# A change to a kernel

A Trainium2 kernel in raw Bass. Each change is traced through the code before it is run; then its result is given, and at the end why.

## The inputs

The reference program's inputs, by name, type and shape:

~~~text
x: float32 [3125, 256]
src: int32 [50000]
dst: int32 [50000]
L0_gnn_thetas: float32 [3, 256, 256]
L0_gnn_phis: float32 [3, 256, 256]
L0_gnn_gammas: float32 [3, 256]
L0_gnn_betas: float32 [3, 256]
L0_mix_wq: float32 [256, 256]
L0_mix_bq: float32 [256]
L0_mix_wk: float32 [256, 256]
L0_mix_bk: float32 [256]
L0_mix_wv: float32 [256, 256]
L0_mix_bv: float32 [256]
L0_mix_wo: float32 [256, 256]
L0_mix_bo: float32 [256]
L0_ffn_gamma: float32 [256]
L0_ffn_beta: float32 [256]
L0_ffn_Wr: float32 [256, 8]
L0_ffn_br: float32 [8]
L0_ffn_W1: float32 [8, 256, 512]
L0_ffn_b1: float32 [8, 512]
L0_ffn_W2: float32 [8, 512, 256]
L0_ffn_b2: float32 [8, 256]
~~~

## The kernel

This version passes the check below. Parts that the changes do not touch are left out, as marked.

~~~python
from contextlib import ExitStack
import numpy as np
import concourse.bass as bass
# ... lines 4 to 9 stand in the diff
ACT = mybir.ActivationFunctionType
AX_X = mybir.AxisListType.X
RMAX = bass.bass_isa.ReduceOp.max
P = 128
N = 3125
D = 256
H2 = D // P
NT = -(-N // P)
NP = NT * P
LAST = N - (NT - 1) * P
NE = 50000
EB = 125
NB = NE // EB
CB = 20
NC = NB // CB
SB = 10
NS = NB // SB
LAYERS = 3
# ... lines 28 to 35 stand in the diff
DH = D // HEADS
EXPERTS = 8
HID = 512
EPS = 1e-5
U = 5
def build(nc, t, out):
    ctx = ExitStack()
    with ctx:
        def sb(name, shape, dt=F32):
            return ctx.enter_context(nc.sbuf_tensor(name, shape, dt))
        phase_sems = []
        def sem(name):
            phase_sems.append(nc.alloc_semaphore(name=name))
            return phase_sems[-1]
# ... lines 50 to 54 left out
        def end_phase():
# ... lines 56 to 59 left out
                        pool.sem_clear(s)
# ... lines 61 to 67 stand in the diff
        lo_dram = dram("lo_dram", (NE,), F16)
# ... lines 69 to 74 stand in the diff
        a_rows = [dram(f"a_rows{l}", (ROWS, D)) for l in range(LAYERS)]
        def flat(ap):
            return ap.rearrange("p a b -> p (a b)")
        held = ctx.enter_context(nc.semaphore("held"))
        def hold(eng, semaphore, value):
            eng.wait_ge(semaphore, value)
            eng.sem_inc(held, 1)
        iota = sb("iota", [P, WIN], F16)
        iota_p = sb("iota_p", [P, 1])
        ident = sb("ident", [P, P])
        rowid = sb("rowid", [P, NT], I32)
# ... lines 86 to 94 stand in the diff
            return c2.enter_context(nc.sbuf_tensor(name, shape, dt))
        oh_hi = sb2("oh_hi", [EB, NB, NT], F16)
        dv_e = sb2("dv_e", [EB, NB])
        within = sb2("within", [P, NS, SB + 1, NT])
# ... lines 99 to 101 left out
        with ExitStack() as c1:
            def sb1(name, shape, dt=F32):
                return c1.enter_context(nc.sbuf_tensor(name, shape, dt))
# ... lines 105 to 127 left out
            bin_f = sb1("bin_f", [P, NT])
# ... lines 129 to 131 left out
            zbins = sb1("zbins", [P, BINS])
            picked = sb1("picked", [P, 4, BINS])
# ... lines 134 to 140 stand in the diff
                sem("bins_made"), sem("bins_summed"), sem("earlier_made"), sem("ranks_ready"))
            tq_i = sb1("tq_i", [P, 2, NT], I32)
            tq_f = sb1("tq_f", [P, 2, NT])
            idv = sb1("idv", [P, NT], I32)
# ... lines 145 to 152 stand in the diff
            small_i = sb1("small_i", [1, 2], I32)
            wf = sb1("wf", [1, P])
            loaded, loaded_x = sem("loaded"), sem("loaded_x")
            made = sem("made")
            dve1 = sem("dve1")
            turned, oh_ready, oh_used = sem("turned"), sem("oh_ready"), sem("oh_used")
# ... lines 159 to 165 stand in the diff
                @block.gpsimd
                def _(pool):
                    pool.iota(iota[:], [[1, WIN]], base=0, channel_multiplier=0,
                              allow_small_or_imprecise_dtypes=True).then_inc(made, 1)
# ... lines 170 to 182 left out
                    pool.wait_ge(made, 10)
                    pool.affine_select(out=upto[:], in_=upto[:], compare_op=ALU.is_gt, fill=0.0, base=0,
                                       pattern=[[1, P]], channel_multiplier=-1).then_inc(made, 1)
# ... lines 186 to 196 stand in the diff
                    r = "(g r e) -> r g e"
                    sp.dma_start(src_r[:], t["src"].rearrange(r, g=q4, r=100)).then_inc(loaded, 16)
                    sp.dma_start(dst_r[:], t["dst"].rearrange(r, g=q4, r=100)).then_inc(loaded, 16)
# ... lines 200 to 256 left out
                def _(dve):
                    count = [0]
                    def step(ins, made=None):
                        ins.then_inc(dve1, 1)
                        count[0] += 1
                        dve.wait_ge(dve1, count[0])
                        if made is not None:
                            dve.sem_inc(made, 1)
# ... lines 265 to 269 left out
                    step(dve.tensor_copy(lo_f[:], lo_i[:]), columns_made)
# ... lines 271 to 276 stand in the diff
                    step(dve.tensor_copy(hi_e[:], ps[1][0:EB, 0:NB]))
# ... lines 278 to 283 stand in the diff
                            dve.tensor_tensor(
                                oh_lo[i][:], iota[0:EB, 0:P].unsqueeze(1).broadcast_to([EB, CB, P]),
# ... lines 286 to 289 left out
                    step(dve.tensor_scalar(ge[:], node_f[:], float(MID), None, ALU.is_ge))
# ... lines 291 to 302 stand in the diff
                    step(ins)
# ... lines 304 to 317 left out
                    for g in range(-(-NT // 4)):
                        m = min(4, NT - 4 * g)
                        dve.wait_ge(ranks_ready, g + 1)
                        for h in range(4 * g, 4 * g + m):
                            ins = dve.tensor_tensor(picked[:, h % 4, :], ps[g][:, (h % 4) * BINS:(h % 4 + 1) * BINS],
# ... lines 323 to 329 left out
                    step(dve.tensor_copy(q_h[:], tq_f[:, 1, :]))
# ... lines 331 to 350 stand in the diff
                    step(dve.tensor_copy(small[:, 0:1], small_i[:, 1:2]))
# ... lines 352 to 360 stand in the diff
                return c3.enter_context(nc.sbuf_tensor(name, shape, dt))
# ... lines 362 to 377 left out
            tab_i = sb3("tab_i", [P, WIN], I32)
            gnum_i = sb3("gnum_i", [WIN // 4, 4], I32)
            gnum = sb3("gnum", [WIN // 4, 4])
            tcmp = sb3("tcmp", [WIN // 4, 4, NT - 1])
# ... lines 382 to 387 stand in the diff
            made2, dve2 = sem("made2"), sem("dve2")
# ... lines 389 to 392 left out
            win_done, win_read = sem("win_done"), sem("win_read")
# ... lines 394 to 401 left out
                    step(c, c % 2, c + 2 < NC, c + 3 < NC)
# ... lines 403 to 409 stand in the diff
                                       pattern=[[1, EB]], channel_multiplier=-1).then_inc(made2, 1)
                    pool.memset(pad_row[:], 0.0).then_inc(made2, 1)
                    pool.wait_ge(made2, 4)
                    pool.iota(pad_row[:, :, D:D + 1].bitcast(I32).rearrange("p a o -> p (a o)"), [[P, 2]], base=N,
                              channel_multiplier=1).then_inc(made2, 1)
# ... lines 415 to 421 left out
                def _(sp):
                    windows = sp.value_load(nwin[0:1, 0:1], min_val=1, max_val=NW)
                    with sp.Fori(0, windows) as w:
                        with sp.Fori(0, NC // 2) as j:
                            for i in range(2):
                                hold(sp, lot_ready, w * NC + 2 * j + i + 1)
                                sp.dma_start(lo_bc[i][:], lo_dram[bass.ds((2 * j + i) * (CB * EB), CB * EB)]
                                             .partition_broadcast(P)).then_inc(lo_loaded[i], 16)
                        hold(sp, table_made, w + 1)
                        sp.dma_start(table_dram[bass.ds(w, 1)].rearrange("o p g -> (o p) g"), tab_i[:]
# ... lines 432 to 438 stand in the diff
                        pe.wait_ge(lot_ready, cc + 3)
# ... lines 440 to 450 left out
                    def before(cc, c, i, qd):
                        pe.wait_ge(eq_masked, cc * QD + qd + 1)
                        for b in range(4 * qd, 4 * qd + 4):
                            r = ps[2 + 2 * i + b // 10][0:EB, (b % 10) * 2 * NT:(b % 10) * 2 * NT + NT]
                            rhs = oh_hi[:, bass.ds(c * CB + b, 1), :].rearrange("e a b -> e (a b)")
                            mm = pe.matmul(r, eqm[qd % 2][:, b % 4, :], rhs, start=False,
                                           stop=b % 10 == 9, skip_group_check=True)
# ... lines 458 to 463 stand in the diff
                            pairs(cc, i, 0)
# ... lines 465 to 485 left out
                        pe.matmul(ps[7][:, 0:WIN], zero2[:, 0:P], zero2[:, 0:WIN], start=True, stop=False,
                                  skip_group_check=True)
                        front(w * NC, 0, 0, lambda qd: None)
                        front(w * NC + 1, 1, 1, lambda qd: None)
# ... lines 490 to 495 stand in the diff
                    some = EXPERTS * NT // PADS
# ... lines 497 to 506 left out
                        def step(c, i, fronts, loads):
                            cc = w * NC + c
                            act.wait_ge(gq_ready, cc + 1)
                            for hb in range(2):
                                b0, b1 = (0, 12) if hb == 0 else (12, CB)
                                for b in range(b0, b1):
                                    ins = act.activation(far[hb][:, b - b0, :], iota[0:EB, 0:P], ACT.Abs,
                                                         bias=gq[i][:, b, 1:2], scale=-1.0)
                                ins.then_inc(far_ready, 1)
                                act.wait_ge(far_ready, cc * 2 + hb + 1)
                                act.wait_ge(hot_used, cc * CB + hot0 - 2 * CB + b1)
                                act.activation(ohq[i][:, b0:b1, :], far[hb][:, 0:b1 - b0, :], ACT.Relu, bias=1.0,
                                               scale=-1.0).then_inc(ohq_ready, 1)
                        chunk_steps(act, step)
                @block.vector
                def _(dve):
                    count = [0]
                    def step1(ins):
                        ins.then_inc(dve2, 1)
                        count[0] += 1
                        dve.wait_ge(dve2, count[0])
                    windows = dve.value_load(nwin[0:1, 0:1], min_val=1, max_val=NW)
                    dve.sem_inc(lot_ready, 2)
                    dve.sem_inc(r_read, 2)
                    dve.sem_inc(hot_used, hot0)
# ... lines 532 to 538 stand in the diff
                    with dve.Fori(0, windows) as w:
                        def one_hots(c, i):
                            cc = w * NC + c
                            for h in range(CB // SB):
                                one = bass.ds(c * (CB // SB) + h, 1)
                                ins = dve.scalar_tensor_tensor(
# ... lines 545 to 560 left out
                        def pick(cc, c, i):
                            dve.wait_ge(r_ready, cc + 1)
                            for hb in range(2):
                                c0 = bass.ds(c * CB + hb * (CB // 2), CB // 2)
                                ins = dve.tensor_tensor(
# ... lines 566 to 574 left out
                        def step(c, i, fronts, loads):
                            cc = w * NC + c
                            dve.wait_ge(gq_ready, cc + 1)
                            for qd in range(QD):
                                if fronts:
# ... lines 580 to 586 stand in the diff
                                one_hots(c + 3, 1 - i)
                            if fronts:
                                dve.wait_ge(ohq_ready, cc * 2 + 2)
                                pick(cc + 2, c + 2, i)
                        for c in range(3):
                            one_hots(c, c % 2)
                            if c < 2:
                                for qd in range(QD):
                                    mask(w * NC + c, qd)
# ... lines 596 to 602 stand in the diff
                        dve.wait_ge(table_chain, w * 2 + 1)
                        dve.tensor_reduce(tsum[:], tcmp[:], AX_X, ALU.add).then_inc(table_chain, 1)
                        dve.wait_ge(table_chain, w * 2 + 2)
# ... lines 606 to 611 stand in the diff
        c4 = ExitStack()
        ctx.callback(c4.close)
        def sb4(name, shape, dt=F32):
            return c4.enter_context(nc.sbuf_tensor(name, shape, dt))
        cR = ExitStack()
        ctx.callback(cR.close)
        def sbr(name, shape, dt=F32):
            return cR.enter_context(nc.sbuf_tensor(name, shape, dt, side="right"))
# ... lines 620 to 627 left out
        tab = sbr("tab", [P, WIN], I32)
# ... lines 629 to 634 stand in the diff
# ... lines 635 to 641 left out
        def flat(ap):
            return ap.rearrange("p a b -> p (a b)")
# ... lines 644 to 707 left out
        def sb5(name, shape, dt=F32):
            return c5.enter_context(nc.sbuf_tensor(name, shape, dt, side="right"))
        QC = 400
        NQ = NP // QC
# ... lines 712 to 723 left out
        q_pos = sb5("q_pos", [P, H2, QC])
# ... lines 725 to 733 stand in the diff
        var_ready, std_ready = sem("var_ready"), sem("std_ready")
        LOADS3 = 16 * (10 + 2 * LAYERS)
        with ExitStack() as c6:
            def sb6(name, shape, dt=F32):
                return c6.enter_context(nc.sbuf_tensor(name, shape, dt, side="right"))
# ... lines 739 to 864 left out
        class Attention:
# ... lines 866 to 971 left out
            def divide(self, dve, i, g, again):
                n = i * H2 + g
                dve.wait_ge(self.nd_ready, n + 1)
                if again:
                    dve.wait_ge(self.o_ready, i * H2)
                dve.tensor_scalar(den[:, g, :], ps[3 + 2 * g][:, 0:QC], 1e-6, None, ALU.add).then_inc(self.den_set, 1)
                dve.wait_ge(self.den_set, 2 * n + 1)
                dve.reciprocal(den[:, g, :], den[:, g, :]).then_inc(self.den_set, 1)
# ... lines 980 to 993 stand in the diff
            else:
                nodes = ProjectNodes(l, apply_norm)
            with nc.Block() as block:
                @block.tensor
                def _(pe):
# ... lines 999 to 1023 stand in the diff
                            bass.IndirectOffsetOnAxis(ap=tab[:, s:s + 1].bitcast(U32), axis=0)
                        ).then_inc(landed[s % K], 16)
                    pool.sem_inc(idx_set, 2 * FIXED)
                    with pool.Fori(0, windows) as w:
# ... lines 1028 to 1030 left out
                        with pool.Fori(done, steps) as c:
                            gc = w * (WIN // K) + c
                            for h in range(2):
# ... lines 1034 to 1037 left out
                                for k in range(HK):
# ... lines 1039 to 1041 left out
                                    ).then_inc(landed[h * HK + k], 16)
# ... lines 1043 to 1084 stand in the diff
                st = [sbr(f"st{k}", [P, D]) for k in range(U)]
# ... lines 1086 to 1138 left out
                    def step(ins):
                        ins.then_inc(dve5, 1)
                        count[0] += 1
                        dve.wait_ge(dve5, count[0])
# ... lines 1143 to 1212 left out
        def sb9(name, shape, dt=F32):
            return c9.enter_context(nc.sbuf_tensor(name, shape, dt, side="right"))
# ... lines 1215 to 1382 left out
                    def step(ins):
                        ins.then_inc(dve6, 1)
                        made[0] += 1
                        dve.wait_ge(dve6, made[0])
# ... lines 1387 to 1554 left out
                    def step(j, k):
                        load(j + 4, k)
# ... lines 1557 to 1570 left out
                    def step(j, k):
                        for i in range(2):
                            n = pool.value_load(before_i[0:1, i, bass.ds(j, 1)], min_val=0, max_val=JOBS)
                            hold(pool, added[i], n * 16 + 16 * SUMS[i])
                        hold(pool, y_done, j + 1)
                        pool.indirect_dma_start(
                            acc, bass.IndirectOffsetOnAxis(ap=yid[k][:].bitcast(U32), axis=0), yo[k][:], None,
                            compute_op=ALU.add).then_inc(added[k], 16)
# ... lines 1579 to 1623 left out
                    def step(j, k):
                        act.wait_ge(h_turned, j + 1)
                        past(act, y_ready, j - 1)
                        act.copy(flat(ht[k][:]), ps[4 + k][:, 0:HID]).then_inc(ht_ready, 1)
                        gelu(j + 2, k)
# ... lines 1629 to 1690 left out
~~~

## The check

Each version is built for the chip and then run in the instruction-level simulator with its race detector on. The run must end, and the outputs must be finite and agree with the reference within bounds. A version can fail by a data race, a semaphore race, a deadlock, NaN or inf, wrong values, a read of memory that it has not written, or a refusal by the build. The simulator fills memory that was never written with NaN and refuses most reads of bytes that still belong to an earlier tile.

## Change 1, to the kernel above

~~~diff
--- before.py
+++ after.py
@@ -4,6 +4,7 @@
 from concourse import mybir
 F32 = mybir.dt.float32
 F16 = mybir.dt.float16
+BF16 = mybir.dt.bfloat16
 I32 = mybir.dt.int32
 U32 = mybir.dt.uint32
 ALU = mybir.AluOpType
@@ -28,8 +29,14 @@
 MID = NP // 2
 ROWS = NP + 1
 K = 8
-WIN = 56 * K
-NW = -(-(NE + NE // P + 2 * NT) // WIN)
+WIN = 64 * K
+HU = 4
+KP = 8
+HOT = HU * P - 1
+HC0 = NT * KP
+HS = HC0 // K
+FIXED = 57
+NW = -(-(NE + NE // P + 2 * NT + HC0) // WIN)
 NEG = -3.0e38
 DEGCAP = 4095
 HEADS = 8
@@ -61,7 +68,8 @@
             for s in phase_sems:
                 nc.release_semaphore(s)
             phase_sems.clear()
-        ps = [ctx.enter_context(nc.psum_tensor(f"bank{i}", [P, 512], F32)) for i in range(8)]
+        banks = ctx.enter_context(nc.psum_tensor("bank", [P, 8 * 512], F32))
+        ps = [banks[:, i * 512:(i + 1) * 512] for i in range(8)]
         def dram(name, shape, dt=F32):
             return nc.dram_tensor(name, shape, dt).ap()
         x_perm = dram("x_perm", (NP, D + 1))
@@ -69,6 +77,7 @@
         key_dram = dram("key_dram", (P, NT))
         table_dram = dram("table_dram", (NW, P, WIN), I32)
         tile_dram = dram("tile_dram", (NW, WIN), I32)
+        hot_dram = dram("hot_dram", (NW, HC0, P), F16)
         XROW = D + 4
         xb_dram = dram("xb_dram", ((EXPERTS * NT + 1) * P, XROW))
         acc = dram("acc", (N + 2 * P, D))
@@ -86,9 +95,13 @@
         nodeid = sb("nodeid", [P, NT], I32)
         xin = sb("xin", [P, NT, D + 1])
         nwin = sb("nwin", [1, 1], I32)
-        nstep = sb("nstep", [1, P], I32)
+        nstep = sb("nstep", [1, NW], I32)
+        nloop = sb("nloop", [1, NW], I32)
+        gone = sb("gone", [1, NW], I32)
+        after = sb("after", [1, NW], I32)
         slotbase = sb("slotbase", [P, NT + 1])
         gam, bet = sb("gam", [P, H2]), sb("bet", [P, H2])
+        hot_on = sb("hot_on", [P, 1])
         c2 = ExitStack()
         ctx.callback(c2.close)
         def sb2(name, shape, dt=F32):
@@ -134,7 +147,22 @@
             nbase = sb1("nbase", [P, NT])
             deg = sb1("deg", [P, NT])
             warm = sb1("warm", [P, 1])
+            batch_top = sb1("batch_top", [100, q4])
+            batch_no = sb1("batch_no", [100, q4], I32)
+            batch_f = sb1("batch_f", [100, q4])
+            cold_from = sb1("cold_from", [P, 1])
+            cold_all = sb1("cold_all", [P, 1])
+            cold_at = sb1("cold_at", [1, 1])
+            blocks = sb1("blocks", [1, NS])
+            block_of = sb1("block_of", [1, 2])
+            where = sb1("where", [1, 2], I32)
+            lead = sb1("lead", [P, NT])
+            cold = sb1("cold", [P, NT])
+            cold_slots = sb1("cold_slots", [P, 1])
+            own_base = sb1("own_base", [P, NT])
+            cold_ready, cold_done = sem("cold_ready"), sem("cold_done")
             iota_i = sb1("iota_i", [P, NT], I32)
+            blocks_i = sb1("blocks_i", [1, NS], I32)
             node_f = sb1("node_f", [P, NT])
             rank = sb1("rank", [P, NT])
             bins_made, bins_summed, earlier_made, ranks_ready = (
@@ -145,8 +173,9 @@
             ge = sb1("ge", [P, NT])
             idf = sb1("idf", [P, NT])
             sel3 = sb1("sel3", [P, NT, NT])
-            tmax = sb1("tmax", [P, NT])
-            tmax_all = sb1("tmax_all", [P, NT])
+            sel4 = sb1("sel4", [P, NT, NT])
+            tmax = sb1("tmax", [P, 2, NT])
+            tmax_all = sb1("tmax_all", [P, 2, NT])
             zeros25 = sb1("zeros25", [P, NT])
             steps_f = sb1("steps_f", [1, P])
             small = sb1("small", [1, 4])
@@ -159,7 +188,7 @@
             hist_ready, hist_used = sem("hist_ready"), sem("hist_used")
             lo_stored = sem("lo_stored")
             tmax_ready, tmax_done = sem("tmax_ready"), sem("tmax_done")
-            n_consts = 16
+            n_consts = 19
             pad_cleared, lo_made = sem("pad_cleared"), sem("lo_made")
             columns_made = sem("columns_made")
             with nc.Block() as block:
@@ -186,11 +215,16 @@
                     pool.memset(not_first_c[:], 1.0).then_inc(made, 1)
                     pool.memset(zbins[:], 0.0).then_inc(made, 1)
                     pool.memset(chunk_sum[:], 0.0).then_inc(made, 1)
-                    pool.wait_ge(made, 14)
+                    pool.iota(batch_no[:], [[100, q4]], base=0, channel_multiplier=1).then_inc(made, 1)
+                    pool.iota(blocks_i[:], [[SB, NS]], base=SB, channel_multiplier=0).then_inc(made, 1)
+                    pool.memset(cold_from[:], -float(NB)).then_inc(made, 1)
+                    pool.wait_ge(made, 17)
                     pool.memset(not_first_c[:, :, 0:1], 0.0).then_inc(made, 1)
                     pool.memset(within[:, :, 0, :], 0.0).then_inc(made, 1)
+                    pool.wait_ge(cold_ready, 1)
+                    pool.partition_all_reduce(cold_all[:], cold_from[:], P, RMAX).then_inc(cold_done, 1)
                     pool.wait_ge(tmax_ready, 1)
-                    pool.partition_all_reduce(tmax_all[:], tmax[:], P, RMAX).then_inc(tmax_done, 1)
+                    pool.partition_all_reduce(flat(tmax_all[:]), flat(tmax[:]), P, RMAX).then_inc(tmax_done, 1)
                     pool.wait_ge(loaded_x, 32)
                 @block.sync
                 def _(sp):
@@ -271,6 +305,7 @@
                     step(dve.tensor_copy(hi_f[:], hi_i[:]), columns_made)
                     step(dve.tensor_scalar(dv_g[:], dst_r[:], float(MID), None, ALU.is_ge))
                     step(dve.scalar_tensor_tensor(dv_f[:], dst_r[:], float(MID), dv_g[:], ALU.subtract, ALU.add), columns_made)
+                    step(dve.tensor_reduce(batch_top[:], dv_f[:], AX_X, ALU.max))
                     dve.wait_ge(turned, 3)
                     dve.tensor_copy(lo_e[:], ps[0][0:EB, 0:NB])
                     dve.tensor_copy(dv_e[:], ps[2][0:EB, 0:NB])
@@ -278,6 +313,12 @@
                     dve.wait_ge(made, n_consts)
                     step(dve.tensor_tensor(oh_hi[:], iota[0:EB, 0:NT].unsqueeze(1).broadcast_to([EB, NB, NT]),
                                            hi_e[:].unsqueeze(2).broadcast_to([EB, NB, NT]), ALU.is_equal))
+                    step(dve.tensor_copy(batch_f[:], batch_no[:]))
+                    step(dve.tensor_scalar(batch_top[:], batch_top[:], float(HOT - MID), float(NB), ALU.is_lt, ALU.mult))
+                    step(dve.tensor_tensor(batch_f[:], batch_f[:], batch_top[:], ALU.add))
+                    step(dve.tensor_reduce(batch_top[:, 0:1], batch_f[:], AX_X, ALU.min))
+                    step(dve.tensor_scalar(cold_from[0:100, :], batch_top[:, 0:1], -1.0, -float(NB), ALU.mult, ALU.max))
+                    dve.sem_inc(cold_ready, 1)
                     with dve.Fori(0, NC // 2) as j:
                         for i in range(2):
                             dve.wait_ge(hist_used, 2 * j + i + 1)
@@ -291,12 +332,27 @@
                     step(dve.tensor_tensor(idf[:], node_f[:], ge[:], ALU.add))
                     step(dve.tensor_copy(idv[:], idf[:]))
                     dve.tensor_copy(xin[:, :, D:D + 1].bitcast(I32), idv[:].unsqueeze(2))
+                    dve.wait_ge(cold_done, 1)
+                    step(dve.tensor_scalar(cold_at[:], cold_all[0:1, :], -1.0, None, ALU.mult))
+                    dve.tensor_copy(blocks[:], blocks_i[:])
+                    step(dve.memset(block_of[:], 0.0))
+                    step(dve.tensor_scalar(blocks[:, 0:NS - 1], blocks[:, 0:NS - 1], cold_at[:, 0:1], None, ALU.is_le))
+                    step(dve.tensor_reduce(block_of[:, 0:1], blocks[:, 0:NS - 1], AX_X, ALU.add))
+                    step(dve.tensor_tensor(block_of[:, 1:2], block_of[:, 0:1], cold_at[:], ALU.add))
+                    step(dve.tensor_copy(where[:], block_of[:]))
                     dve.wait_ge(hist_used, NC + 2)
                     step(dve.tensor_copy(chunk_sum[:, :, 1:NS + 1], within[:, :, SB, :].rearrange("p s t -> p t s")))
                     step(dve.tensor_tensor_scan(flat(chunk_pre[:]), flat(not_first_c[:]), flat(chunk_sum[:]), 0.0,
                                                 ALU.mult, ALU.add))
                     dve.tensor_copy(deg[:], chunk_pre[:, :, NS])
-                    step(dve.tensor_scalar(bin_f[:], chunk_pre[:, :, NS], float(BINS - 1), None, ALU.min))
+                    block = dve.value_load(where[0:1, 0:1], min_val=0, max_val=NS - 1)
+                    entry = dve.value_load(where[0:1, 1:2], min_val=0, max_val=NS * (SB + 1) - 1)
+                    step(dve.tensor_tensor(lead[:], chunk_pre[:, :, bass.ds(block, 1)].rearrange("p t o -> p (t o)"),
+                                           within[:].rearrange("p s b t -> p (s b) t")[:, bass.ds(entry, 1), :]
+                                           .rearrange("p o t -> p (o t)"), ALU.add))
+                    step(dve.tensor_scalar(lead[:], lead[:], float(KP), None, ALU.min))
+                    step(dve.tensor_tensor(cold[:], deg[:], lead[:], ALU.subtract))
+                    step(dve.tensor_scalar(bin_f[:], cold[:], float(BINS - 1), None, ALU.min))
                     for h in range(NT):
                         ins = dve.tensor_scalar(bins[:, h % U, h // U, :], iota[:, 0:BINS], bin_f[:, h:h + 1], None,
                                                 ALU.is_equal)
@@ -331,20 +387,30 @@
                     shape = [P, NT, NT]
                     step(dve.tensor_tensor(sel3[:], iota[:, 0:NT].unsqueeze(2).broadcast_to(shape),
                                            tq_f[:, 0, :].unsqueeze(1).broadcast_to(shape), ALU.is_equal))
-                    step(dve.tensor_tensor(sel3[:], sel3[:], deg[:].unsqueeze(1).broadcast_to(shape), ALU.mult))
-                    step(dve.tensor_reduce(tmax[:], sel3[:], AX_X, ALU.max))
+                    for i, count_of in enumerate((cold, deg)):
+                        step(dve.tensor_tensor(sel4[:], sel3[:], count_of[:].unsqueeze(1).broadcast_to(shape), ALU.mult))
+                        step(dve.tensor_reduce(tmax[:, i, :], sel4[:], AX_X, ALU.max))
                     dve.sem_inc(tmax_ready, 1)
                     dve.wait_ge(tmax_done, 1)
+                    step(dve.tensor_reduce(cold_slots[:], tmax_all[:, 0, :], AX_X, ALU.add))
+                    step(dve.tensor_scalar(hot_on[:], cold_slots[:], float(WIN - HC0), None, ALU.is_le))
+                    step(dve.tensor_tensor(tmax_all[:, 0, :], tmax_all[:, 0, :], tmax_all[:, 1, :], ALU.subtract))
+                    step(dve.scalar_tensor_tensor(tmax_all[:, 0, :], tmax_all[:, 0, :], hot_on[:, 0:1], tmax_all[:, 1, :],
+                                                  ALU.mult, ALU.add))
                     step(dve.memset(slotbase[:, 0:1], 0.0))
-                    step(dve.tensor_tensor_scan(slotbase[:, 1:NT + 1], tmax_all[:], zeros25[:], 0.0, ALU.add, ALU.add))
+                    step(dve.tensor_tensor_scan(slotbase[:, 1:NT + 1], tmax_all[:, 0, :], zeros25[:], 0.0, ALU.add, ALU.add))
+                    step(dve.tensor_scalar(own_base[:], iota[:, 0:NT], 1.0, float(KP), ALU.add, ALU.mult))
+                    step(dve.scalar_tensor_tensor(own_base[:], own_base[:], hot_on[:, 0:1], slotbase[:, 0:NT], ALU.mult, ALU.add))
                     step(dve.tensor_tensor(sel3[:], iota[:, 0:NT].unsqueeze(1).broadcast_to(shape),
                                            tq_f[:, 0, :].unsqueeze(2).broadcast_to(shape), ALU.is_equal))
-                    step(dve.tensor_tensor(sel3[:], sel3[:], slotbase[:, 0:NT].unsqueeze(1).broadcast_to(shape), ALU.mult))
+                    step(dve.tensor_tensor(sel3[:], sel3[:], own_base[:].unsqueeze(1).broadcast_to(shape), ALU.mult))
                     step(dve.tensor_reduce(nbase[:], sel3[:], AX_X, ALU.add))
+                    step(dve.tensor_scalar(lead[:], lead[:], hot_on[:, 0:1], None, ALU.mult))
+                    step(dve.tensor_tensor(nbase[:], nbase[:], lead[:], ALU.subtract))
                     dve.tensor_tensor(chunk_base[:], chunk_pre[:, :, 0:NS].rearrange("p t s -> p s t"),
                                       nbase[:].unsqueeze(1).broadcast_to([P, NS, NT]), ALU.add)
                     spw = WIN // K
-                    step(dve.tensor_scalar(small[:, 0:1], slotbase[0:1, NT:NT + 1], float(K - 1), None, ALU.add))
+                    step(dve.tensor_scalar(small[:, 0:1], slotbase[0:1, NT:NT + 1], float(HC0 + K - 1), None, ALU.add))
                     step(dve.tensor_copy(small_i[:, 0:1], small[:, 0:1]))
                     step(dve.tensor_scalar(small_i[:, 1:2], small_i[:, 0:1], K.bit_length() - 1, None,
                                            ALU.logical_shift_right))
@@ -352,9 +418,17 @@
                     step(dve.tensor_scalar(steps_f[:], wf[:], small[:, 0:1], None, ALU.is_lt))
                     step(dve.tensor_reduce(small[:, 1:2], steps_f[:], AX_X, ALU.add))
                     step(dve.tensor_copy(nwin[:], small[:, 1:2]))
+                    step(dve.tensor_scalar(small[:, 1:2], small[:, 1:2], -1.0, None, ALU.add))
+                    step(dve.tensor_scalar(steps_f[:], wf[:], 1.0 / (WIN // K), 1.0, ALU.mult, ALU.add))
+                    step(dve.tensor_scalar(after[:], steps_f[:, 0:NW], small[:, 1:2], None, ALU.min))
+                    step(dve.tensor_scalar(gone[:], wf[:, 0:NW], float(-HS), 0.0, ALU.add, ALU.max))
+                    step(dve.memset(gone[:, 0:1], FIXED - HS))
                     step(dve.tensor_scalar(wf[:], wf[:], small[:, 0:1], -1.0, ALU.subtract, ALU.mult))
                     step(dve.tensor_scalar(wf[:], wf[:], 1.0, float(spw), ALU.max, ALU.min))
-                    step(dve.tensor_copy(nstep[:], wf[:]))
+                    step(dve.tensor_scalar(wf[:, 0:1], wf[:, 0:1], float(FIXED + 1), None, ALU.max))
+                    step(dve.tensor_copy(nstep[:], wf[:, 0:NW]))
+                    step(dve.tensor_scalar(wf[:, 0:1], wf[:, 0:1], -float(FIXED), None, ALU.add))
+                    step(dve.tensor_copy(nloop[:], wf[:, 0:NW]))
         end_phase()
         with ExitStack() as c3:
             def sb3(name, shape, dt=F32):
@@ -382,6 +456,17 @@
             tsum = sb3("tsum", [WIN // 4, 4])
             tof = sb3("tof", [WIN // 4, 4], I32)
             pad_row = sb3("pad_row", [P, 2, XROW])
+            code = sb3("code", [EB, WIN], F16)
+            own_col = sb3("own_col", [NT, NT])
+            tile_from = sb3("tile_from", [NT, 1])
+            begun = sb3("begun", [NT, WIN], F16)
+            ones_t = sb3("ones_t", [NT, EB], F16)
+            step_up = sb3("step_up", [P, 1])
+            hot_code = sb3("hot_code", [EB, HC0])
+            tab_h = sb3("tab_h", [P, HC0])
+            hot_t = sb3("hot_t", [HC0 // 2, 2, P], F16)
+            begun_made, tiles_counted, hot_made, hot_turned, hot_copied = (
+                sem(s) for s in ("begun_made", "tiles_counted", "hot_made", "hot_turned", "hot_copied"))
             pads_stored = sem("pads_stored")
             scattered = gsem("scattered")
             PADS = 5
@@ -403,7 +488,7 @@
             with nc.Block() as block:
                 @block.gpsimd
                 def _(pool):
-                    pool.iota(gnum_i[:], [[1, 4]], base=0, channel_multiplier=4).then_inc(made2, 1)
+                    pool.iota(gnum_i[:], [[1, 4]], base=-HC0, channel_multiplier=4).then_inc(made2, 1)
                     pool.memset(earlier[:], 1.0).then_inc(made2, 1)
                     pool.wait_ge(made2, 2)
                     pool.affine_select(out=earlier[:], in_=earlier[:], compare_op=ALU.is_gt, fill=0.0, base=0,
@@ -432,7 +517,10 @@
                                      ).then_inc(table_stored, 16)
                         sp.dma_start(tile_dram[bass.ds(w, 1)].rearrange("o (p g) -> (o p) g", g=4), tof[:]
                                      ).then_inc(table_stored, 16)
-                        hold(sp, table_stored, w * 32 + 32)
+                        hold(sp, hot_copied, w + 1)
+                        sp.dma_start(hot_dram[bass.ds(w, 1)].rearrange("o (j p) q -> p (o j) q", j=2), hot_t[:]
+                                     ).then_inc(table_stored, 16)
+                        hold(sp, table_stored, w * 48 + 48)
                 @block.tensor
                 def _(pe):
                     def look_up(cc, i):
@@ -458,6 +546,8 @@
                         if qd == QD - 1:
                             mm.then_inc(r_ready, 1)
                     windows = pe.value_load(nwin[0:1, 0:1], min_val=1, max_val=NW)
+                    pe.wait_ge(begun_made, 1)
+                    pe.matmul(ps[6][0:EB, 0:WIN], ones_t[:], begun[:], start=True, stop=True).then_inc(tiles_counted, 1)
                     with pe.Fori(0, windows) as w:
                         def front(cc, c, i, tables):
                             look_up(cc, i)
@@ -490,6 +580,11 @@
                         chunk_steps(pe, step)
                         pe.matmul(ps[7][:, 0:WIN], zero2[:, 0:P], zero2[:, 0:WIN], start=False, stop=True,
                                   skip_group_check=True).then_inc(win_done, 1)
+                        pe.wait_ge(hot_made, w + 1)
+                        half = HC0 // 2
+                        for j in range(2):
+                            mm = pe.transpose(ps[0][0:half, j * P:(j + 1) * P], tab_h[:, j * half:(j + 1) * half], ident[:])
+                        mm.then_inc(hot_turned, 1)
                 @block.scalar
                 def _(act):
                     act.wait_ge(made2, 5)
@@ -532,7 +627,22 @@
                     dve.memset(zero2[:], 0.0)
                     for i in range(2):
                         dve.tensor_copy(xw[i][:, :, 1, :], q_h[:].unsqueeze(1).broadcast_to([P, CB, NT]))
-                    dve.memset(wshift[:], 0.0)
+                    dve.memset(wshift[:], -float(HC0))
+                    dve.memset(ones_t[:], 1.0)
+                    step1(dve.tensor_tensor(own_col[:], slotbase[0:NT, 0:NT], ident[0:NT, 0:NT], ALU.mult))
+                    step1(dve.tensor_reduce(tile_from[:], own_col[:], AX_X, ALU.add))
+                    step1(dve.tensor_scalar(tile_from[:], tile_from[:], float(HC0), None, ALU.add))
+                    step1(dve.tensor_scalar(begun[:], iota[0:NT, :], tile_from[:, 0:1], None, ALU.is_ge))
+                    dve.sem_inc(begun_made, 1)
+                    step1(dve.tensor_scalar(step_up[:], hot_on[:], float(KP), None, ALU.mult))
+                    step1(dve.tensor_tensor(hot_code[:].rearrange("p (t k) -> p t k", k=KP),
+                                            iota[0:EB, 0:HC0].rearrange("p (t k) -> p t k", k=KP),
+                                            slotbase[0:EB, 0:NT].unsqueeze(2).broadcast_to([EB, NT, KP]), ALU.add))
+                    step1(dve.tensor_scalar(hot_code[:], hot_code[:], float(HC0 + 300), hot_on[0:EB, 0:1], ALU.add, ALU.mult))
+                    dve.wait_ge(tiles_counted, 1)
+                    step1(dve.scalar_tensor_tensor(code[:], ps[6][0:EB, 0:WIN], step_up[0:EB, 0:1], iota[0:EB, :],
+                                                   ALU.mult, ALU.add))
+                    step1(dve.tensor_scalar(code[:, 0:HC0], hot_code[:], -300.0, None, ALU.add))
                     dve.wait_ge(made2, 3)
                     step1(dve.tensor_copy(gnum[:], gnum_i[:]))
                     dve.sem_inc(win_read, 1)
@@ -580,7 +690,7 @@
                                     mask(cc + 2, qd)
                                 for b in range(4 * qd, 4 * qd + 4):
                                     dve.wait_ge(hot_used, cc * CB + b + 1 - RG + hot0)
-                                    dve.tensor_scalar(ohg[b % RG][:], iota[0:EB, :], gq[i][:, b, 0:1],
+                                    dve.tensor_scalar(ohg[b % RG][:], code[:], gq[i][:, b, 0:1],
                                                       dv_e[:, bass.ds(c * CB + b, 1)], ALU.is_equal, ALU.mult
                                                       ).then_inc(ohg_ready, 1)
                             if loads:
@@ -596,7 +706,10 @@
                                 pick(w * NC + c, c, c)
                         chunk_steps(dve, step)
                         dve.wait_ge(win_done, w + 1)
-                        dve.tensor_scalar(tab_i[:], ps[7][:, 0:WIN], float(MID), None, ALU.add).then_inc(win_read, 1)
+                        dve.tensor_scalar(tab_h[:], ps[7][:, 0:HC0], float(MID), float(HOT), ALU.add, ALU.min
+                                          ).then_inc(hot_made, 1)
+                        dve.tensor_scalar(tab_i[:], ps[7][:, 0:WIN], float(MID), None, ALU.add)
+                        dve.tensor_copy(code[:], iota[0:EB, :])
                         dve.tensor_tensor(tcmp[:], slotbase[0:WIN // 4, 1:NT].unsqueeze(1).broadcast_to([WIN // 4, 4, NT - 1]),
                                           gnum[:].unsqueeze(2).broadcast_to([WIN // 4, 4, NT - 1]),
                                           ALU.is_le).then_inc(table_chain, 1)
@@ -606,6 +719,11 @@
                         dve.tensor_scalar(wshift[:], wshift[:], float(WIN), None, ALU.add)
                         dve.tensor_scalar(gnum[:], gnum[:], float(WIN), None, ALU.add)
                         dve.tensor_scalar(tof[:], tsum[:], float(D), None, ALU.mult).then_inc(table_made, 1)
+                        dve.wait_ge(hot_turned, w + 1)
+                        dve.tensor_copy(hot_t[:].rearrange("p j q -> p (j q)"), ps[0][0:HC0 // 2, 0:2 * P]
+                                        ).then_inc(hot_copied, 1)
+                        dve.wait_ge(hot_copied, w + 1)
+                        dve.sem_inc(win_read, 1)
                         dve.wait_ge(table_made, w + 1)
         c2.close()
         end_phase()
@@ -629,6 +747,7 @@
         tiles_of = sbr("tiles_of", [1, WIN], I32)
         best = sbr("best", [P, NT * D])
         first_step = sbr("first_step", [1, P], I32)
+        iota_u = sbr("iota_u", [P, HU])
         issued = sbr("issued", [1, P], I32)
         def tile_loop(eng, body, last=None):
             for k in range(U):
@@ -725,9 +844,12 @@
         q_exp = sb5("q_exp", [P, H2, QC])
         den = sb5("den", [P, H2, QC])
         quot = sb5("quot", [P, H2, QC])
-        k_pos = [sb5(f"k_pos{k}", [P, D]) for k in range(U)]
-        k_exp = [sb5(f"k_exp{k}", [P, D]) for k in range(U)]
-        vf = [sb5(f"vf{k}", [P, H2, P + 1]) for k in range(U)]
+        shared_room = sb5("shared_room", [P, 2 * HU * KP * P // 2])
+        KV = 2 * D + H2 * (P + 1)
+        k_pos = [shared_room[:, k * KV:k * KV + D] for k in range(U)]
+        k_exp = [shared_room[:, k * KV + D:k * KV + 2 * D] for k in range(U)]
+        vf = [shared_room[:, k * KV + 2 * D:(k + 1) * KV].rearrange("p (g e) -> p g e", g=H2) for k in range(U)]
+        assert U * KV <= HU * KP * P
         loaded3, x_loaded, neg_made, neg_stored = sem("loaded3"), sem("x_loaded"), sem("neg_made"), sem("neg_stored")
         w_sub, w_turned, w_copied = sem("w_sub"), sem("w_turned"), sem("w_copied")
         dve3, norm_ready, x_turned, x_copied = sem("dve3"), sem("norm_ready"), sem("x_turned"), sem("x_copied")
@@ -980,14 +1102,35 @@
                 dve.wait_ge(self.den_set, 2 * n + 2)
                 dve.tensor_tensor(quot[:, g, :], ps[2 + 2 * g][:, 0:QC], den[:, g, :], ALU.mult
                                   ).then_inc(self.quot_ready, 1)
-        FIXED = 48
-        assert FIXED * K < -(-NE // P) and FIXED < WIN // K
-        ALONE = 16
-        assert ALONE + 4 * NQ < -(-NE // (P * K)) and ALONE + 4 * NQ < WIN // K
+        assert FIXED < WIN // K
+        DIVIDE0 = 12
+        def after_step(l):
+            if l == 0:
+                return [(None if i < DIVIDE0 or i >= DIVIDE0 + NQ else i - DIVIDE0, i - DIVIDE0 - NQ) for i in range(FIXED - HS)]
+            return [(None, i - 5) for i in range(FIXED - HS)]
         for l in range(LAYERS):
             first_set, tab_loaded, idx_set, used, win_over = (
                 sem(f"{s}_{l}") for s in ("first_set", "tab_loaded", "idx_set", "used", "win_over"))
             landed = [gsem(f"landed{k}_{l}") for k in range(K)]
+            rows_loaded, hi_made, mid_made, left1, left2, low_made = (
+                sem(f"{s}_{l}") for s in ("rows_loaded", "hi_made", "mid_made", "left1", "left2", "low_made"))
+            spread = [sem(f"spread{b}_{l}") for b in range(2)]
+            picked_made, hot_done, hot_best, hot_maxed = (
+                sem(f"{s}_{l}") for s in ("picked_made", "hot_done", "hot_best", "hot_maxed"))
+            cH = ExitStack()
+            cR.callback(cH.close)
+            def sbh(name, shape, dt=F32):
+                return cH.enter_context(nc.sbuf_tensor(f"{name}_{l}", shape, dt, side="right"))
+            hot_rows = sbh("hot_rows", [P, HU, D])
+            parts = [sbh(f"part{i}", [P, HU, D], BF16) for i in range(3)]
+            wanted = [sbh(f"wanted{b}", [P, KP * P], F16) for b in range(2)]
+            if l == 0:
+                half = HU * KP * P // 2
+                pick1 = [shared_room[:, b * half:(b + 1) * half].bitcast(BF16).rearrange("p (u q) -> p u q", u=HU)
+                         for b in range(2)]
+            else:
+                pick1 = [sbh(f"pick{b}", [P, HU, KP * P], BF16) for b in range(2)]
+            hot_max = sbh("hot_max", [P, D])
             if l == 0:
                 attention = Attention()
                 nodes = ProjectNodes(0, lambda n, k: nc.scalar.copy(xs[k][:], f_t[:, :, bass.ds(n * P, P)]))
@@ -999,25 +1142,62 @@
                     nodes.tensor(pe)
                     if l == 0:
                         attention.tensor(pe)
+                        pe.wait_ge(attention.o_read, 2 * NQ)
+                    pe.wait_ge(low_made, 1)
+                    for n in range(NT):
+                        b = n % 2
+                        pe.wait_ge(picked_made, n + 1)
+                        if n >= 2:
+                            pe.wait_ge(hot_best, n - 1)
+                        for k in range(KP):
+                            c0 = (b * KP + k) * D
+                            for u in range(HU):
+                                for i in range(3):
+                                    mm = pe.matmul(banks[:, c0:c0 + D], pick1[b][:, u, k * P:(k + 1) * P], parts[i][:, u, :],
+                                                   start=u == 0 and i == 0, stop=u == HU - 1 and i == 2,
+                                                   skip_group_check=True)
+                        mm.then_inc(hot_done, 1)
                 @block.scalar
                 def _(act):
+                    act.wait_ge(rows_loaded, 48)
+                    act.copy(parts[0][:], hot_rows[:]).then_inc(hi_made, 1)
+                    act.wait_ge(left1, 1)
+                    act.copy(parts[1][:], hot_rows[:]).then_inc(mid_made, 1)
+                    act.wait_ge(left2, 1)
+                    act.copy(parts[2][:], hot_rows[:]).then_inc(low_made, 1)
                     nodes.scalar(act)
                     if l == 0:
                         attention.scalar(act)
                 @block.sync
                 def _(sp):
+                    r = "(u p) d -> p u d"
+                    last = (HU - 1) * P
+                    sp.dma_start(hot_rows[:, 0:HU - 1, :], a_rows[l][0:last, :].rearrange(r, p=P)).then_inc(rows_loaded, 16)
+                    sp.dma_start(hot_rows[0:P - 1, HU - 1, :], a_rows[l][last:HOT, :]).then_inc(rows_loaded, 16)
+                    sp.dma_start(hot_rows[P - 1:P, HU - 1, :], a_rows[l][MID:MID + 1, :]).then_inc(rows_loaded, 16)
+                    def spread_tile(n):
+                        if n >= 2:
+                            sp.wait_ge(picked_made, n - 1)
+                        sp.dma_start(wanted[n % 2][:], hot_dram[0, n * KP:(n + 1) * KP, :].rearrange("k q -> (k q)")
+                                     .partition_broadcast(P)).then_inc(spread[n % 2], 16)
                     windows = sp.value_load(nwin[0:1, 0:1], min_val=1, max_val=NW)
+                    sp.wait_ge(win_over, 1)
+                    sp.dma_start(tab[:], table_dram[0]).then_inc(tab_loaded, 16)
+                    sp.dma_start(tiles_of[:], tile_dram[0:1]).then_inc(tab_loaded, 16)
+                    for n in range(NT):
+                        spread_tile(n)
                     with sp.Fori(0, windows) as w:
-                        hold(sp, win_over, w + 1)
-                        sp.dma_start(tab[:], table_dram[bass.ds(w, 1)].rearrange("o p g -> (o p) g")
+                        hold(sp, win_over, w + 2)
+                        nxt = sp.value_load(after[0:1, bass.ds(w, 1)], min_val=0, max_val=NW - 1)
+                        sp.dma_start(tab[:], table_dram[bass.ds(nxt, 1)].rearrange("o p g -> (o p) g")
                                      ).then_inc(tab_loaded, 16)
-                        sp.dma_start(tiles_of[:], tile_dram[bass.ds(w, 1)]).then_inc(tab_loaded, 16)
+                        sp.dma_start(tiles_of[:], tile_dram[bass.ds(nxt, 1)]).then_inc(tab_loaded, 16)
                 @block.gpsimd
                 def _(pool):
                     windows = pool.value_load(nwin[0:1, 0:1], min_val=1, max_val=NW)
                     pool.wait_ge(first_set, 1)
                     pool.wait_ge(tab_loaded, 32)
-                    for s in range(FIXED * K):
+                    for s in range(HC0, FIXED * K):
                         pool.wait_ge(used, s + 1)
                         pool.indirect_dma_start(
                             ring[s % K][:], None, a_rows[l],
@@ -1043,42 +1223,74 @@
                 @block.vector
                 def _(dve):
                     windows = dve.value_load(nwin[0:1, 0:1], min_val=1, max_val=NW)
-                    def gather_step(w, c):
-                        gc = w * (WIN // K) + c
+                    def pick_rows(n):
+                        b = n % 2
+                        dve.wait_ge(spread[b], 16 * (n // 2 + 1))
+                        if n >= 2:
+                            dve.wait_ge(hot_done, n - 1)
+                        for u in range(HU):
+                            ins = dve.tensor_scalar(pick1[b][:, u, :], wanted[b][:], iota_u[:, u:u + 1], None, ALU.is_equal)
+                        ins.then_inc(picked_made, 1)
+                    def hot_tile(n):
+                        b = n % 2
+                        dve.wait_ge(hot_done, n + 1)
+                        dve.tensor_reduce(hot_max[:], banks[:, b * KP * D:(b + 1) * KP * D]
+                                          .rearrange("p (k f) -> p f k", f=D), AX_X, ALU.max).then_inc(hot_best, 1)
+                        if n + 2 < NT:
+                            pick_rows(n + 2)
+                        m = best[:, n * D:(n + 1) * D]
+                        dve.wait_ge(hot_best, n + 1)
+                        dve.tensor_tensor(m, m, hot_max[:], ALU.max).then_inc(hot_maxed, 1)
+                        dve.wait_ge(hot_maxed, n + 1)
+                    def gather_step(c, n):
                         _, offs = nc.values_load_multi_w_load_instructions(
                             tiles_of[0:1, bass.ds(c * K, K)], engines=[mybir.EngineType.DVE],
                             min_val=0, max_val=(NT - 1) * D)
                         for k in range(K):
                             m = best[:, bass.ds(offs[k], D)]
-                            dve.wait_ge(landed[k], gc * 16 + 16)
-                            dve.wait_ge(used, gc * K + K + k)
+                            dve.wait_ge(landed[k], n * 16 + 16)
+                            dve.wait_ge(used, n * K + HC0 + K + k)
                             dve.tensor_tensor(m, m, ring[k][:], ALU.max).then_inc(used, 1)
-                    dve.memset(first_step[:, 0:1], ALONE + 4 * NQ if l == 0 else 0)
                     dve.memset(first_step[:, 1:P], 0)
+                    dve.memset(first_step[:, 0:1], FIXED)
                     dve.memset(issued[:, 1:P], 0)
                     dve.memset(issued[:, 0:1], FIXED).then_inc(first_set, 1)
-                    dve.sem_inc(used, K)
+                    dve.sem_inc(used, K + HC0)
                     dve.sem_inc(win_over, 1)
-                    dve.wait_ge(first_set, 1)
-                    if l == 0:
-                        dve.wait_ge(tab_loaded, 32)
-                        with dve.Fori(0, ALONE) as c:
-                            gather_step(0, c)
-                        def chunk(i, again):
-                            for s in range(4):
-                                gather_step(0, ALONE + i * 4 + s)
-                                if s % 2 == 0:
-                                    attention.divide(dve, i, s // 2, again)
-                        chunk(0, False)
-                        with dve.Fori(1, NQ) as i:
-                            chunk(i, True)
+                    for u in range(HU):
+                        ins = dve.tensor_scalar(iota_u[:, u:u + 1], iota_p[:], float(u * P), None, ALU.add)
+                    ins.then_inc(first_set, 1)
+                    dve.wait_ge(first_set, 2)
+                    dve.wait_ge(hi_made, 1)
+                    dve.tensor_tensor(hot_rows[:], hot_rows[:], parts[0][:], ALU.subtract).then_inc(left1, 1)
+                    dve.wait_ge(mid_made, 1)
+                    dve.tensor_tensor(hot_rows[:], hot_rows[:], parts[1][:], ALU.subtract).then_inc(left2, 1)
+                    dve.wait_ge(tab_loaded, 32)
+                    plan = after_step(l)
+                    for i, (c, n) in enumerate(plan):
+                        if n in (-2, -1):
+                            if l == 0 and n == -2:
+                                dve.wait_ge(attention.kv_used, NT)
+                            pick_rows(n + 2)
+                        if 0 <= n < NT:
+                            hot_tile(n)
+                        gather_step(HS + i, i)
+                        if c is not None:
+                            for g in range(2):
+                                attention.divide(dve, c, g, c > 0)
                     with dve.Fori(0, windows) as w:
                         dve.wait_ge(tab_loaded, w * 32 + 32)
-                        steps = dve.value_load(nstep[0:1, bass.ds(w, 1)], min_val=1, max_val=WIN // K)
-                        done = dve.value_load(first_step[0:1, bass.ds(w, 1)], min_val=0, max_val=ALONE + 4 * NQ)
-                        with dve.Fori(done, steps) as c:
-                            gather_step(w, c)
+                        left = dve.value_load(nloop[0:1, bass.ds(w, 1)], min_val=1, max_val=WIN // K)
+                        done = dve.value_load(first_step[0:1, bass.ds(w, 1)], min_val=0, max_val=FIXED)
+                        past = dve.value_load(gone[0:1, bass.ds(w, 1)], min_val=0, max_val=NW * WIN // K)
+                        with dve.Fori(0, left) as c:
+                            at = nc.s_assert_within(done + c, 0, WIN // K - 1, skip_runtime_bounds_check_because=
+                                                    "left is the window's steps less those done")
+                            gather_step(at, past + c)
                         dve.sem_inc(win_over, 1)
+                    for n in range(max(0, plan[-1][1] + 1), NT):
+                        hot_tile(n)
+            cH.close()
             if l == 0:
                 c5.close()
                 agg_t = sb4("agg_t", [P, H2, NP])
~~~

### Trace

1. Hunks in order.
- Constants: BF16; WIN 448 to 512; HU=4, KP=8, HOT=511, HC0=200, HS=25, FIXED=57, NW=99.
- PSUM: eight bank tensors become views of one `banks`. DRAM gains `hot_dram`.
- Persistent SBUF: `nstep` narrowed; `nloop`, `gone`, `after`, `hot_on` added.
- Phase 1: batch maxima, `cold_at`, `lead`, `cold`, `sel4`, doubled `tmax`; `cold_ready`, `cold_done`; `n_consts` 19.
- Phase 2: `code`, `begun`, `hot_code`, `tab_h`, `hot_t`; banks 6 and 0; `table_stored` 48 per window.
- Attention: `shared_room` backs `k_pos`, `k_exp`, `vf`.
- Layers: `hot_rows`, `parts`, `wanted`, `pick1`, `hot_max`; twelve semaphores; table prefetch; a static plan of 32 gather steps.

2. Count of `made`: three instructions are added before `pool.wait_ge(made, 17)` and two follow, giving 19. `cold_from[0:100]` is written after DVE waits for 19, so its memset is ordered. Pool reduces after `cold_ready`; DVE reads after `cold_done`. Closed.

3. Can the dynamic index `entry` leave `within`? `block_of` counts thresholds 10..390 not above `cold_at`, so it is 0..39. `entry = block + cold_at`, at most 39+400=439, and 40*11-1=439. Entry block*11+(cold_at-10*block) equals block+cold_at, so the prefix is the intended one. `where` is written inside `step`, before both loads.

4. Do slot codes agree with ranks? With hot on, tile t's own base is 8(t+1)+slotbase_t, and `nbase` is lowered by `lead`. Cold item j is at 8(t+1)+slotbase_t+j, plus 200 from `wshift=-200`. Table column g=200+slotbase_t+j has t+1 begun tiles, so its code is g+8(t+1): equal. A hot column 8t+k has code 8t+k+slotbase_t+200: equal too. The largest code is 712, exact in F16. With hot off, hot columns hold -300 and match nothing.

5. Bank 6 is counted into before the loop. DVE reads it into `code` and only then performs `dve.sem_inc(win_read, 1)`. The PE line that waits on `win_read` is left out. At the window's end `hot_made` follows `win_done`; the two transposes write bank 0 columns 0..255; DVE copies them and raises `win_read` after `hot_copied`. SP waits 48 per window before the next window's loads, which protects `hot_t`. Hot entries are capped at 511, exact in F16.

6. Gather counts: the first issued slot is 200, waiting for used 201 with 208 preset. Slot 208 waits 209, after ring 0 is consumed. Step 25 has n=0 and waits `landed` 16 and `used` 208. Plan step 31 has n=31; the loop starts at step 57 with `gone[0]`=32. Window 1 starts at n=64-25=39. `nloop[0]` is nstep-57, at least 1. These agree.

7. Layer 0, last plan entry: i=31, n=31-12-8=11. `hot_tile(11)` calls `pick_rows(13)`, so `picked_made` is 14. SP runs all `spread_tile(n)` before its window loop. Tile 15 needs 14; tile 16 needs 15 and blocks. DVE enters `with dve.Fori(0, windows)`. Window 0 needs only `tab_loaded` 32, already met. Does window 1 close? It needs 64, which SP issues only after the blocked spreads, whose picks come after DVE's window loop. With two windows this is a deadlock in layer 0; with one, DVE leaves the loop and releases SP.

8. How many windows? `hot_on` holds when cold slots are at most 312, and then 200+312=512 is one window. With it off, at least about 390 edge slots plus 200 need two. The input data is not printed. FIXED=57 and WIN=512 are sized for one window with 257 to 312 cold slots, so the one-window route looks intended. Layers 1 and 2 reach n=26 before the loop and cannot block this way.

9. Hot tiles: b=0 uses banks 0-3, b=1 banks 4-7. Each bank takes two groups of 256 columns in sequence. The second `start` clears bits, not the finished first group's data, as the Trainium skill's PSUM page says. PE reuses a half after `hot_best` n-1, DVE reuses `pick1[b]` after `hot_done` n-1, SP reuses `wanted` after `picked_made` n-1. `hot_max` is rewritten only after `hot_maxed`. Three BF16 parts cover 24 bits, and -3e38 stays finite.

10. Shared room: KV=770, 5*770=3850 within 4096. `pick_rows(0)` waits `kv_used` NT. Attention banks are protected by `o_read` 16. For later layers PE passes from `nodes.tensor(pe)` to bank 0 with no printed wait for ACT's last evacuation; the banks and the closing waits of that class are left out, so this stays open.

11. Final prefetch: after the last window SP waits `win_over` w+2 and loads `tab` again. DVE waits only up to windows*32, so the last 32 counts of `tab_loaded` are waited for by no printed line. The next layer's load writes `tab` again. Is that ordered? The Trainium skill's DMA page says that two DMAs on one queue are not ordered in their writes. The rewrite follows the block exit and a second block, most of whose lines are left out. This is the weakest new place, and the printed lines do not settle it.

12. Splitting: ACT copies after `rows_loaded` 48; DVE subtracts after `hi_made`, then `mid_made`; ACT continues after `left1` and `left2`. PE waits `low_made`. `first_set` rises to 2 on one engine in order, so Pool's wait of 1 still covers `issued`. Row 511 is filled from row MID. Operands are legal for their engines.

13. Weighing: ranked first is the deadlock of step 7, certain for two windows but apparently not met with data that fits one. The unwaited prefetch of step 11 and the node banks of step 10 rest on omitted lines. The riskiest access that does close is `pick1` over attention's buffers, closed by `dve.wait_ge(attention.kv_used, NT)`. A narrow pass is expected.

Verdict before the run: it passes the check (chance of passing: 55 in 100).

### Result

The version failed with a semaphore race.

~~~text
SemaphoreRace: Pool (I-14771) clears semaphore 172:tab_loaded_0 from 64 to 0 but is not ordered after these increments of it, which may then land after it:
  SP (I-8212) (incremented it to 48)
  SP (I-8217) (incremented it to 64)
~~~

## Trying a fix

Step 11 found it: I-8212 (to 48) and I-8217 (to 64) are the final prefetch into `tab` and `tiles_of`, the 32 counts of `tab_loaded_0` that no printed line awaits before Pool's I-14771 clears 64. Waiting on SP also covers layers 1 and 2.

~~~diff
--- before.py
+++ after.py
@@ -1193,4 +1193,5 @@
                                      ).then_inc(tab_loaded, 16)
                         sp.dma_start(tiles_of[:], tile_dram[bass.ds(nxt, 1)]).then_inc(tab_loaded, 16)
+                        hold(sp, tab_loaded, w * 32 + 64)
                 @block.gpsimd
                 def _(pool):
~~~

Before pass w, 32 + 32w counts are issued, and the pass adds 32, so `w * 32 + 64` is met by those loads alone and cannot deadlock. SP leaves the block only after both prefetches land, which orders the clear and the next layer's `tab` load. No memory is added. The remaining risk is a hidden fault in layers 1 and 2, chiefly the node banks of step 10. Chance of passing: 85 in 100.

The patched version passed the check.

The pass confirms that the unawaited prefetch caused the failure, and with one window no second fault was reported. It leaves the two-window deadlock of step 7 untested, and the patched version was not run on a chip. The patch cures the fault. In trips before the last the added wait is redundant, since the next `win_over` wait already implies it. DVE could instead wait after its window loop and the `hot_tile` loop that follows it (not run).

## Why change 1 failed

The rule, from the message, is that a clear must be ordered after every earlier increment of its semaphore. A wait on `tab_loaded` orders only the increments of it that it counts, and the fault here needs nothing more than an SP load whose completion nobody awaits before the clear. Before the change SP loaded exactly one table per window, and DVE's wait for `w * 32 + 32` covered all counts.

On a chip the hazard is real in principle. The Trainium skill's DMA page ties the full increment of 16 to data having landed, not to issue. Whether a late increment would fall after the clear is a matter of timing that no run shows.

The trace in hindsight. Step 11 reached the place and counted the unawaited increments correctly. It then asked only whether two loads of `tab` could overlap, and left the point open. It never asked what happens to the semaphore itself. `tab_loaded` is made by `sem(...)`, which appends to `phase_sems`, and `end_phase` prints `pool.sem_clear(s)`. Unless a left-out line waited for the prefetch, that meant a semaphore race even with one window. Step 13 instead left the place as resting on omitted lines, and a pass was forecast.

Step 7's deadlock holds on recount: tile 16 needs `picked_made` 15 and only 14 exist before DVE's loop. It needs two windows, the run had one, and the repair leaves those lines, so the patched version still has it (not run).

Step 4 gives the largest code as 712; 511 + 200 is 711, which changes nothing.

To carry over. When a load becomes a prefetch of the next trip, count its semaphore's total increments against the highest wait, and give the last, unconsumed load a wait before the semaphore is cleared, or do not issue that load.
